# Semaphore baselines raised by one in the general attention path and for the output-store semaphore

A Trainium2 kernel in raw Bass, reviewed for correctness before it was run.

## The reference

~~~python
import numpy as np
import jax
import jax.numpy as jnp
def _softmax(x, axis=-1):
    return jax.nn.softmax(x, axis=axis)
def _gelu(x):
    return jax.nn.gelu(x, approximate=True)
def _silu(x):
    return jax.nn.silu(x)
def _sigmoid(x):
    return jax.nn.sigmoid(x)
def _layernorm(x, axis=-1, eps=1e-05):
    m = jnp.mean(x, axis=axis, keepdims=True)
    v = jnp.var(x, axis=axis, keepdims=True)
    return (x - m) / jnp.sqrt(v + eps)
def _scatter_add(tgt, idx, src, axis=0):
    return tgt.at[idx].add(src)
def _segment_sum(src, seg, n):
    return jax.ops.segment_sum(src, seg, n)
kernel_name = 'mk_flamingo_gated_d1_seqx_r8_ec2f2a'
def setup_inputs(seed: int=0):
    np.random.seed(seed)
    _w = jnp.asarray
    def _rec_inputs():
        import jax
        import jax.numpy as jnp
        _rk = jax.random.key(seed)
        x = -0.0003929 + 0.9999 * jax.random.normal(jax.random.fold_in(_rk, 1), (32, 56, 512), jnp.float32)
        _lenS = 56 - jax.random.randint(jax.random.fold_in(_rk, 7), (32,), 0, max(1, 56 // 4) + 1, jnp.int32)
        _lenS2 = 1500 - jax.random.randint(jax.random.fold_in(_rk, 8), (32,), 0, max(1, 1500 // 4) + 1, jnp.int32)
        _ctx_4096P = jax.random.normal(jax.random.fold_in(_rk, 11), (32, 16, 512), jnp.float32)
        _ctx_4096c = jax.random.dirichlet(jax.random.fold_in(_rk, 511), 0.3 * jnp.ones((16,), jnp.float32), (32, 1500))
        _ctx_4096t = jnp.einsum('bsk,bkd->bsd', _ctx_4096c, _ctx_4096P)
        _ctx_4096t = _ctx_4096t * jax.lax.rsqrt(jnp.mean(jnp.square(_ctx_4096t)) + 1e-12) * 0.953939
        ctx_4096 = 2.81802e-05 + 1.00001 * (_ctx_4096t + 0.3 * jax.random.normal(jax.random.fold_in(_rk, 611), (32, 1500, 512), jnp.float32))
        _validS = jnp.arange(56)[None, :] < _lenS[:, None]
        _validS2 = jnp.arange(1500)[None, :] < _lenS2[:, None]
        _causal = jnp.tril(jnp.ones((56, 56), dtype=bool))
        mask_SxS2_bk0 = jnp.logical_not(jnp.broadcast_to(_validS2[0:1, :], (56, 1500)))
        _g = jax.random.normal(jax.random.fold_in(_rk, 9001), (2, 1), jnp.float32)
        _g = jnp.sign(_g) * jnp.maximum(jnp.abs(_g), 1.0) + (_g == 0) * 1.0
        g_xattn = _g[0]
        g_ffn = _g[1]
        return (x, ctx_4096, mask_SxS2_bk0, g_xattn, g_ffn)
    x, ctx_4096, mask_SxS2_bk0, g_xattn, g_ffn = _rec_inputs()
    def _L0_xattn_setup():
        import jax, jax.numpy as jnp
        import numpy as np
        N_HEAD = 32
        D_MODEL = 512
        N_KV_GROUPS = 8
        D_HEAD = D_MODEL // N_HEAD
        H_PER_G = N_HEAD // N_KV_GROUPS
        KV_DIM = N_KV_GROUPS * D_HEAD
        B, S = (2, 256)
        key = jax.random.key(seed)
        ks = jax.random.split(key, 8)
        q = jax.random.normal(ks[0], (B, S, D_MODEL), dtype=jnp.float32)
        k = jax.random.normal(ks[1], (B, S, D_MODEL), dtype=jnp.float32)
        v = jax.random.normal(ks[2], (B, S, D_MODEL), dtype=jnp.float32)
        mask = jnp.tril(jnp.ones((S, S), dtype=bool))
        w_q = jax.random.uniform(ks[3], (D_MODEL, D_MODEL), dtype=jnp.float32) * 0.02
        w_k = jax.random.uniform(ks[4], (KV_DIM, D_MODEL), dtype=jnp.float32) * 0.02
        w_v = jax.random.uniform(ks[5], (KV_DIM, D_MODEL), dtype=jnp.float32) * 0.02
        w_out = jax.random.uniform(ks[6], (D_MODEL, D_MODEL), dtype=jnp.float32) * 0.02
        return {'q': q, 'k': k, 'v': v, 'w_q': w_q, 'w_k': w_k, 'w_v': w_v, 'w_out': w_out, 'mask': mask}
    _L0_xattn_all = _L0_xattn_setup()
    _L0_xattn_in = {k: v for k, v in _L0_xattn_all.items() if k in ('w_q', 'w_k', 'w_v', 'w_out')}
    del _L0_xattn_all
    def _L0_ffn_setup():
        import jax, jax.numpy as jnp
        import numpy as np
        B, S, D = (4, 256, 512)
        NUM_EXPERTS, TOP_K = (3, 2)
        def _expert_outputs(h, w1, b1, w2, b2):
            pre = jnp.einsum('bsd,edf->ebsf', h, w1) + b1[:, None, None, :]
            act = jnp.stack([jnp.tanh(pre[0]), jax.nn.gelu(pre[1], approximate=False), jax.nn.silu(pre[2])])
            return jnp.einsum('ebsf,efd->ebsd', act, w2) + b2[:, None, None, :]
        key = jax.random.key(seed)
        ks = jax.random.split(key, 8)
        scale_in = 1.0 / np.sqrt(D)
        scale_gate = 1.0 / np.sqrt(D + 1)
        return {'h': jax.random.normal(ks[0], (B, S, D), dtype=jnp.float32), 'gate_w': jax.random.uniform(ks[1], (D + 1, NUM_EXPERTS), minval=-scale_gate, maxval=scale_gate, dtype=jnp.float32), 'gate_b': jnp.zeros((NUM_EXPERTS,), dtype=jnp.float32), 'w1': jax.random.uniform(ks[2], (NUM_EXPERTS, D, D), minval=-scale_in, maxval=scale_in, dtype=jnp.float32), 'b1': jnp.zeros((NUM_EXPERTS, D), dtype=jnp.float32), 'w2': jax.random.uniform(ks[3], (NUM_EXPERTS, D, D), minval=-scale_in, maxval=scale_in, dtype=jnp.float32), 'b2': jnp.zeros((NUM_EXPERTS, D), dtype=jnp.float32)}
    _L0_ffn_all = _L0_ffn_setup()
    _L0_ffn_in = {k: v for k, v in _L0_ffn_all.items() if k in ('gate_w', 'gate_b', 'w1', 'b1', 'w2', 'b2')}
    del _L0_ffn_all
    return {'x': x, 'ctx_4096': ctx_4096, 'mask_SxS2_bk0': mask_SxS2_bk0, 'g_xattn': g_xattn, 'g_ffn': g_ffn, 'L0_xattn_w_q': _L0_xattn_in['w_q'], 'L0_xattn_w_k': _L0_xattn_in['w_k'], 'L0_xattn_w_v': _L0_xattn_in['w_v'], 'L0_xattn_w_out': _L0_xattn_in['w_out'], 'L0_ffn_gate_w': _L0_ffn_in['gate_w'], 'L0_ffn_gate_b': _L0_ffn_in['gate_b'], 'L0_ffn_w1': _L0_ffn_in['w1'], 'L0_ffn_b1': _L0_ffn_in['b1'], 'L0_ffn_w2': _L0_ffn_in['w2'], 'L0_ffn_b2': _L0_ffn_in['b2']}
def reference(x, ctx_4096, mask_SxS2_bk0, g_xattn, g_ffn, L0_xattn_w_q, L0_xattn_w_k, L0_xattn_w_v, L0_xattn_w_out, L0_ffn_gate_w, L0_ffn_gate_b, L0_ffn_w1, L0_ffn_b1, L0_ffn_w2, L0_ffn_b2):
    import jax
    import jax.numpy as jnp
    def _L0_xattn_ref(q, k, v, w_q, w_k, w_v, w_out, mask):
        import jax, jax.numpy as jnp
        import numpy as np
        N_HEAD = 32
        D_MODEL = 512
        N_KV_GROUPS = 8
        D_HEAD = D_MODEL // N_HEAD
        H_PER_G = N_HEAD // N_KV_GROUPS
        KV_DIM = N_KV_GROUPS * D_HEAD
        B, S = (2, 256)
        b, n, _ = q.shape
        s = k.shape[1]
        query = q @ w_q.T
        key = k @ w_k.T
        value = v @ w_v.T
        query = query.reshape(b, n, N_HEAD, D_HEAD).transpose(0, 2, 1, 3)
        query = query.reshape(b, N_KV_GROUPS, H_PER_G, n, D_HEAD)
        key = key.reshape(b, s, N_KV_GROUPS, D_HEAD).transpose(0, 2, 1, 3)
        value = value.reshape(b, s, N_KV_GROUPS, D_HEAD).transpose(0, 2, 1, 3)
        scores = jnp.einsum('bghnd,bgsd->bghns', query, key) / D_HEAD ** 0.5
        scores = jnp.where(mask, scores, jnp.finfo(scores.dtype).min)
        attention = jax.nn.softmax(scores, axis=-1)
        out = jnp.einsum('bghns,bgsd->bghnd', attention, value)
        out = out.transpose(0, 3, 1, 2, 4).reshape(b, n, D_MODEL)
        return out @ w_out.T
    def _L0_ffn_ref(h, gate_w, gate_b, w1, b1, w2, b2):
        import jax, jax.numpy as jnp
        import numpy as np
        B, S, D = (4, 256, 512)
        NUM_EXPERTS, TOP_K = (3, 2)
        def _expert_outputs(h, w1, b1, w2, b2):
            pre = jnp.einsum('bsd,edf->ebsf', h, w1) + b1[:, None, None, :]
            act = jnp.stack([jnp.tanh(pre[0]), jax.nn.gelu(pre[1], approximate=False), jax.nn.silu(pre[2])])
            return jnp.einsum('ebsf,efd->ebsd', act, w2) + b2[:, None, None, :]
        b, s, d = h.shape
        vision_len = int(s * 0.3)
        text_strength = jnp.mean(jnp.abs(h[:, vision_len:, :]), axis=(1, 2), keepdims=True)
        vision_strength = jnp.mean(jnp.abs(h[:, :vision_len, :]), axis=(1, 2), keepdims=True)
        modality_ratio = text_strength / (vision_strength + 1e-08)
        modality_ratio = jnp.broadcast_to(modality_ratio, (b, s, 1))
        router_input = jnp.concatenate([h, modality_ratio], axis=-1)
        gate_logits = router_input @ gate_w + gate_b
        gate_scores = jax.nn.softmax(gate_logits, axis=-1)
        top_val, top_idx = jax.lax.top_k(gate_scores, TOP_K)
        top_val = top_val / (jnp.sum(top_val, axis=-1, keepdims=True) + 1e-08)
        expert_out = _expert_outputs(h, w1, b1, w2, b2)
        moe_out = jnp.zeros_like(h)
        batch_idx = jnp.arange(b)
        for i in range(TOP_K):
            j = top_idx[:, 0, i]
            out_i = expert_out[j, batch_idx]
            moe_out = moe_out + top_val[..., i:i + 1] * out_i
        return moe_out
    x = x + jnp.tanh(g_xattn[0]) * _L0_xattn_ref(_layernorm(x, axis=-1), ctx_4096, ctx_4096, L0_xattn_w_q, L0_xattn_w_k, L0_xattn_w_v, L0_xattn_w_out, mask_SxS2_bk0)
    x = x + jnp.tanh(g_ffn[0]) * _L0_ffn_ref(_layernorm(x, axis=-1), L0_ffn_gate_w, L0_ffn_gate_b, L0_ffn_w1, L0_ffn_b1, L0_ffn_w2, L0_ffn_b2)
    return x
_drawn_inputs = setup_inputs
def setup_inputs(seed=0):
    import zlib
    import numpy as np
    out = dict(_drawn_inputs(seed))
    spreads = {'L0_ffn_gate_b': (0.0, 0.379), 'L0_ffn_b1': (0.0, 0.342), 'L0_ffn_b2': (0.0, 0.296)}
    factors = {'L0_xattn_w_q': 8.0, 'L0_xattn_w_k': 8.0, 'L0_xattn_w_out': 4.989}
    for name, (base, spread) in spreads.items():
        noise = np.random.default_rng([zlib.crc32(name.encode()), seed]).standard_normal(out[name].shape)
        drawn = base * np.exp(spread * noise) if base else spread * noise
        out[name] = jnp.asarray(drawn.astype(out[name].dtype))
    for name, factor in factors.items():
        out[name] = (out[name] * factor).astype(out[name].dtype)
    return out
~~~

## The kernel before

This version passed the check below.

Parts that the change does not touch are left out, as marked.

~~~python
from contextlib import ExitStack
import concourse.bass as bass
from concourse import mybir
ALU = mybir.AluOpType
ACT = mybir.ActivationFunctionType
AX = mybir.AxisListType
F32 = mybir.dt.float32
BF16 = mybir.dt.bfloat16
I32 = mybir.dt.int32
U8 = mybir.dt.uint8
P = 128
WIN = 32
S = P // WIN
LN_EPS = 1e-5
BIG = 1e30
PLAN = (
    [(f"S{b}", b, "this") for b in range(4)]
    + [("hT0", 4, "prev"), ("hT1", 5, "prev"), ("ctxT", 6, "next"), ("gate", 7, "prev"), ("K", 4, "next")]
    + [("up0", 5, "prev"), ("up1", 6, "prev"), ("PT0", 0, "this"), ("PT1", 1, "this"), ("up2", 7, "prev")]
    + [("O0", 0, "this"), ("O1", 1, "this"), ("PT2", 2, "this"), ("PT3", 3, "this"), ("up3", 4, "prev")]
    + [("O2", 2, "this"), ("O3", 3, "this"), ("up4", 5, "prev"), ("up5", 6, "prev"), ("V", 7, "next")]
    + [("xT0", 4, "next"), ("xT1", 5, "next"), ("rank", 6, "prev"), ("dn0", 7, "prev")]
# ... lines 23 to 26 left out
BANK = {item: bank for item, bank, _ in PLAN}
def flamingo_block(nc, x, ctx_rows, mask, g_attn, g_ffn, wq, wk, wv, wo, gate_w, gate_r, gate_b, w1, b1, w2, b2, out):
    TOK, DM = x.shape
    NBATCH, KEYS, _ = ctx_rows.shape
    NQ = TOK // NBATCH
    U = 2 * NQ
    DUOS = TOK // (2 * U)
    NB = NBATCH // DUOS
    KC = DM // P
    NG, DH, HG = 8, 16, 4
    J = NG // S
    HP = HG // 2
    OC = S * DH + S
    NE = 3
    VIS = int(NQ * 0.3)
    LAST = KEYS - WIN
# ... lines 43 to 53 left out
    class Turn:
# ... lines 55 to 57 left out
        def before(self, item, bank=None):
# ... lines 59 to 66 left out
            if self.kind == "mid":
                return (self.D - 1) * in_turn("mid", bank) + at
            at += (DUOS - 2) * in_turn("mid", bank)
            if self.kind == "last":
                return at
            return at + in_turn("last", bank)
    def over_turns(eng, body):
        body(Turn("lead", -1))
        body(Turn("first", 0))
        with eng.Fori(1, DUOS - 1) as D:
            body(Turn("mid", D))
        body(Turn("last", DUOS - 1))
        body(Turn("tail", DUOS))
    WINDOWS = KEYS // WIN
    OVERLAP = (WINDOWS + 1) * WIN - KEYS
# ... lines 82 to 85 left out
    with ExitStack() as stack:
        def sb(name, shape, dt=F32):
            return stack.enter_context(nc.sbuf_tensor(name, shape, dt))
        def sem(name):
            return stack.enter_context(nc.semaphore(name))
        bank = [stack.enter_context(nc.psum_tensor(f"bank{i}", [P, 512], F32)) for i in range(8)]
# ... lines 92 to 128 left out
        KB = sb("KB", [P, NB, NG, WIN])
        VB = sb("VB", [P, NB, J, OC])
# ... lines 131 to 136 left out
        QT = sb("QT", [P, NB, HG, NQ])
        top = sb("top", [U, NB, HP * J * S])
        probs = sb("probs", [U, NB, HP * J * S, WIN])
        PT = sb("PT", [P, NB, HP * J, U])
# ... lines 141 to 143 left out
        OT = sb("OT", [P, 2, HG, 2, NQ])
# ... lines 145 to 220 left out
        y_based = sem("y_based")
        y_stored = sem("y_stored")
        waits_carried = sem("waits_carried")
        g_loaded = sem("g_loaded")
        g_pe = sem("g_pe")
        g_act = sem("g_act")
        g_dve = sem("g_dve")
        g_cleared = sem("g_cleared")
        g_scaled = sem("g_scaled")
# ... lines 230 to 235 left out
        G_PE = 3 + 3 * NB
        G_ACT = 1 + 2 * NB
        G_DVE = 3 + 6 * NB
# ... lines 239 to 246 left out
        def _(sp):
            sp.dma_start(mask_sb[:], mask).then_inc(mask_loaded, 16)
            sp.dma_start(wk_sb[:], wk).then_inc(wkv_loaded, 16)
            sp.dma_start(wv_sb[:], wv).then_inc(wkv_loaded, 16)
            sp.dma_start(wq_sb[:], wq).then_inc(wq_loaded, 16)
            sp.wait_ge(verdict_ready, 1)
            start = sp.value_load(verdict_i[0:1, 0:1], min_val=0, max_val=LAST)
            flag = sp.value_load(verdict_i[0:1, 1:2], min_val=0, max_val=1)
            def body(turn):
                D = turn.D
                if turn.next:
                    N = D + 1
                    if turn.kind != "lead":
                        sp.wait_ge(ctx_read, N)
                        carried(sp)
                        sp.wait_ge(xn_ready, 2 * N)
                        carried(sp)
                    for b in range(NB):
                        sp.dma_start(ctx_sb[WIN * b:WIN * (b + 1), :],
                                     ctx_v[N, b, bass.ds(start, WIN), :]).then_inc(ctx_loaded, 16)
                    sp.dma_start(x_sb[:], x_v[N]).then_inc(x_loaded, 16)
                if turn.kind == "lead":
                    sp.dma_start(wo_sb[:], wo).then_inc(wo_loaded, 16)
                    sp.dma_start(w1_sb[:], w1).then_inc(w1_loaded, 16)
                    sp.dma_start(w2_sb[:], w2).then_inc(w2_loaded, 16)
                if turn.this:
                    if turn.kind != "first":
                        sp.wait_ge(ln2_stats, 2 * D)
                        carried(sp)
                    sp.dma_start(xr[:], x_v[D]).then_inc(xr_loaded, 16)
                    def window(n, first_key, last):
                        sp.wait_ge(g_pe, n * G_PE)
                        carried(sp)
                        for b in range(NB):
                            sp.dma_start(g_ctx[WIN * b:WIN * (b + 1), :],
                                         ctx_v[D, b, bass.ds(first_key, WIN), :]).then_inc(g_loaded, 16)
                    general(sp, flag, D, window)
                if turn.prev:
                    taken(sp, turn, "dn2")
                    carried(sp)
                    taken(sp, turn, "dn5")
                    carried(sp)
                    sp.dma_start(out_v[D - 1], y[:]).then_inc(y_stored, 16)
            over_turns(sp, body)
            sp.wait_ge(y_stored, 16 * DUOS)
        @block.gpsimd
        def _(pool):
            steps = [0]
            g = nc.gpsimd
            def made(ins):
                steps[0] += 1
                ins.then_inc(setup_pool, 1)
                pool.wait_ge(setup_pool, steps[0])
            def keep(t, op, fill, base, pattern, mult):
                made(g.affine_select(out=t, in_=t, compare_op=op, fill=fill, base=base, pattern=pattern,
                                     channel_multiplier=mult))
            g.iota(key_down, [[-1, KEYS]], base=KEYS, channel_multiplier=0, allow_small_or_imprecise_dtypes=True)
            made(g.iota(key_up, [[1, KEYS]], base=1, channel_multiplier=0, allow_small_or_imprecise_dtypes=True))
            g.memset(ident[:], 0.0)
            made(g.memset(pair_ident[:], 0.0))
            keep(ident[:], ALU.not_equal, 1.0, 0, [[-1, P]], 1)
            keep(pair_ident[:].rearrange("p (a q) -> p a q", a=2), ALU.not_equal, 1.0, 0, [[0, 2], [-1, NQ]], 1)
            for dst, src in ((b1_sb[:], b1), (gw_sb[:], gate_w), (gr_sb[:], gate_r.broadcast_to([U, NE])),
                             (gb_sb[:], gate_b.broadcast_to([U, NE])), (gains[:, 0:1], g_attn.broadcast_to([U, 1])),
                             (gains[:, 1:2], g_ffn.broadcast_to([U, 1])),
                             (b2_sb[:].rearrange("p e d -> p (e d)"), b2.broadcast_to([U, NE * DM]))):
                pool.dma_start(dst, src).then_inc(small_loaded, 16)
            g.memset(group_sel[:], 1.0)
            g.memset(s_sel[:], 1.0)
            g.memset(text_sel[:], 1.0 / ((NQ - VIS) * DM))
            g.memset(vision_sel[:], 1.0 / (VIS * DM))
            g.memset(first_sel[:], 0.0)
            g.memset(minus_half[:], -0.5)
            g.memset(eps_col[:], LN_EPS)
            g.memset(g_VB[:], 0.0)
            made(g.memset(VB[:], 0.0))
            keep(group_sel[:], ALU.is_ge, 0.0, 0, [[-DH, NG]], 1)
            keep(group_sel[:], ALU.is_ge, 0.0, DH - 1, [[DH, NG]], -1)
            keep(s_sel[:], ALU.is_ge, 0.0, 0, [[-WIN, S]], 1)
            keep(s_sel[:], ALU.is_ge, 0.0, WIN - 1, [[WIN, S]], -1)
            keep(text_sel[:], ALU.is_ge, 0.0, -VIS, [[-NQ, 2], [0, NQ]], 1)
            keep(text_sel[:], ALU.is_ge, 0.0, NQ - 1, [[NQ, 2], [0, NQ]], -1)
            keep(vision_sel[:], ALU.is_ge, 0.0, 0, [[-NQ, 2], [0, NQ]], 1)
            keep(vision_sel[:], ALU.is_ge, 0.0, VIS - 1, [[NQ, 2], [0, NQ]], -1)
            keep(first_sel[:], ALU.not_equal, 1.0, 0, [[-NQ, 2], [0, NQ]], 1)
            for values in (g_VB, VB):
                last = g.tensor_copy(values[:, :, :, S * DH:].rearrange("p b j s -> p (b j) s"),
                                     s_sel[:].unsqueeze(1).broadcast_to([P, NB * J, S]))
            last.then_inc(consts_ready, 1)
            pool.wait_ge(alive_ready, 1)
            def body(turn):
                D = turn.D
                if turn.next:
                    N = D + 1
                    pool.wait_ge(ln1_mean, 2 * N + 2)
                    g.tensor_tensor(ln1_r[:, 0, :], ln1_mv[:, :, 1], eps_col[:], ALU.add).then_inc(ln1_step, 1)
                    pool.wait_ge(ln1_step, 2 * N + 1)
                    g.tensor_tensor(ln1_r[:, 1, :], ln1_r[:, 0, :], minus_half[:], ALU.pow).then_inc(ln1_step, 1)
                    pool.wait_ge(ln1_step, 2 * N + 2)
                    g.tensor_tensor(ln1_r[:, 2, :], ln1_r[:, 1, :], alive[:].broadcast_to([U, 2]), ALU.mult).then_inc(ln1_rstd, 1)
                if turn.prev:
                    pool.wait_ge(coef_ready, D)
                    pool.wait_ge(y_stored, 16 * (D - 1))
                    for u in range(2):
                        for e in range(NE):
                            n = 10 * (D - 1) + 5 * u + 2 * e
                            g.tensor_tensor(b2_part[:, u, :], b2_sb[:, e, :], coef[:, u, e:e + 1].broadcast_to([U, DM]),
                                            ALU.mult).then_inc(b2_step, 1)
                            pool.wait_ge(b2_step, n + 1)
                            last = g.tensor_tensor(y[:, u, :], (x1 if e == 0 else y)[:, u, :], b2_part[:, u, :], ALU.add)
                            if e < NE - 1:
                                last.then_inc(b2_step, 1)
                                pool.wait_ge(b2_step, n + 2)
                        last.then_inc(y_based, 1)
                if turn.this:
                    for u in range(2):
                        pool.wait_ge(sums_inverted, 2 * D + u + 1)
                        for b in (2 * u, 2 * u + 1):
                            last = g.tensor_tensor(On[:, b],
                                                   O_sb[:, b, :, 0:S * DH].rearrange("p t (s d) -> p t s d", s=S),
                                                   O_rec[:, b].unsqueeze(3).broadcast_to([U, HP * J, S, DH]), ALU.mult)
                        last.then_inc(on_ready, 1)
                    for u in range(2):
                        pool.wait_ge(ln2_mean, 2 * D + u + 1)
                        g.tensor_tensor(ln2_r[:, u, 0:1], ln2_mv[:, u, 1:2], eps_col[:, 0:1], ALU.add).then_inc(ln2_step, 1)
                        pool.wait_ge(ln2_step, 2 * D + u + 1)
                        g.tensor_tensor(ln2_r[:, u, 1:2], ln2_r[:, u, 0:1], minus_half[:, 0:1], ALU.pow).then_inc(ln2_rstd, 1)
            over_turns(pool, body)
        @block.scalar
        def _(sca):
            a = nc.scalar
            sca.wait_ge(small_loaded, 16 * 7)
            a.activation(tanh_g[:], gains[:], ACT.Tanh).then_inc(gains_ready, 1)
            a.activation(b1_half[:], b1_sb[:, 2, :], ACT.Copy, scale=0.5).then_inc(gains_ready, 1)
            sca.wait_ge(gains_ready, 2)
            sca.wait_ge(verdict_ready, 1)
            flag = sca.value_load(verdict_i[0:1, 1:2], min_val=0, max_val=1)
            def body(turn):
                D = turn.D
                def exps(b):
                    taken(sca, turn, f"S{b}")
                    a.activation(probs[:, b], probs[:, b], ACT.Exp).then_inc(probs_ready, 1)
                def up(i, func, dst, bias, scale=1.0):
                    full(sca, turn, f"up{i}")
                    for m in range(2):
                        k = 2 * (i % 2) + m
                        ins = a.activation(dst[:, k, :], bank[BANK[f"up{i}"]][:, m * 2 * U:(m + 1) * 2 * U], func,
                                           bias=bias[:, k:k + 1], scale=scale)
                    return ins
                if turn.prev:
                    for u in range(2):
                        free = full(sca, turn, f"hT{u}")
                        a.activation(hT[:, :, u, :], bank[BANK[f"hT{u}"]][:, 0:KC * U].rearrange("p (k t) -> p k t", k=KC),
                                     ACT.Copy).then_inc(free, 1)
                if turn.next:
                    free = full(sca, turn, "ctxT")
                    a.activation(ctxT_sb[:].rearrange("p k n -> p (k n)"), bank[BANK["ctxT"]][:], ACT.Copy).then_inc(free, 1)
                if turn.this:
                    exps(0)
                    exps(1)
                if turn.prev:
                    for i in (0, 1):
                        up(i, ACT.Tanh, act[:, 0], b1_sb[:, 0, :]).then_inc(bank_free[BANK[f"up{i}"]], 1)
                if turn.this:
                    exps(2)
                    exps(3)
                if turn.prev:
                    sca.wait_ge(logits_ready, D)
                    a.activation(sc[:], sc[:], ACT.Exp).then_inc(gate_exp, 1)
                if turn.this:
                    def window(n, first_key, last):
                        sca.wait_ge(g_pe, n * G_PE + 1)
                        a.activation(g_ctxT[:].rearrange("p k n -> p (k n)"), bank[0][:], ACT.Copy).then_inc(g_act, 1)
                        for b in range(NB):
                            sca.wait_ge(g_dve, n * G_DVE + 3 + 6 * b + 4)
                            a.activation(g_decay[:], g_decay[:], ACT.Exp).then_inc(g_act, 1)
                            a.activation(probs[:, b], probs[:, b], ACT.Exp).then_inc(g_act, 1)
                    general(sca, flag, D, window)
                if turn.prev:
                    for i in (2, 3):
                        up(i, ACT.Gelu, act[:, 1], b1_sb[:, 1, :]).then_inc(bank_free[BANK[f"up{i}"]], 1)
                    for i in (4, 5):
                        up(i, ACT.Tanh, silu_t, b1_half, scale=0.5).then_inc(silu_tanh, 1)
                if turn.next:
                    for u in range(2):
                        free = full(sca, turn, f"xT{u}")
                        a.activation(xnT[:, u].rearrange("p k t -> p (k t)"), bank[BANK[f"xT{u}"]][:, 0:KC * U],
                                     ACT.Copy).then_inc(free, 1)
                    for u in range(2):
                        free = full(sca, turn, f"Q{u}")
                        a.activation(QT[:, 2 * u:2 * u + 2].rearrange("p b c q -> p c b q"),
                                     bank[BANK[f"Q{u}"]][:, 0:HG * U].rearrange("p (c b q) -> p c b q", c=HG, b=2),
                                     ACT.Copy, scale=DH ** -0.5).then_inc(free, 1)
                if turn.this:
                    for u in range(2):
                        free = full(sca, turn, f"OT{u}")
                        for b in range(2):
                            last = a.activation(OT[:, u, :, b, :],
                                                bank[BANK[f"OT{u}"]][:, b * HG * NQ:(b + 1) * HG * NQ].rearrange("p (c q) -> p c q", c=HG),
                                                ACT.Copy)
                        last.then_inc(free, 1)
                    for u in range(2):
                        sca.wait_ge(h_ready, 2 * D + u + 1)
                        a.activation(h_abs[:, u, :], h[:, u, :], ACT.Abs, accum_out=h_sum[:, u:u + 1]).then_inc(h_summed, 1)
            over_turns(sca, body)
        @block.vector
        def _(dve):
            v = nc.vector
            steps = [0]
            def step(ins):
                steps[0] += 1
                ins.then_inc(mask_step, 1)
                dve.wait_ge(mask_step, steps[0])
            dve.wait_ge(mask_loaded, 16)
            dve.wait_ge(setup_pool, 1)
            step(v.tensor_tensor(seen_at, mask_sb[:], key_down, ALU.mult))
            step(v.tensor_reduce(ends[:, 0:1], seen_at, AX.X, ALU.max))
            step(v.tensor_tensor(seen_at, mask_sb[:], key_up, ALU.mult))
            step(v.tensor_reduce(ends[:, 1:2], seen_at, AX.X, ALU.max))
            step(v.tensor_scalar(row_any[:], ends[:, 1:2], 0.0, None, ALU.is_gt))
            v.tensor_copy(row_any_bf[:], row_any[:])
            v.tensor_scalar(ends[:, 2:3], row_any[:], -1.0, None, ALU.mult)
            v.memset(verdict[:], 0.0).then_inc(ends_ready, 1)
            dve.wait_ge(ends_turned, 1)
            step(v.tensor_reduce(verdict[:, 0:3], bank[0][0:1, 0:3 * NQ].rearrange("p (e q) -> p e q", e=3), AX.X, ALU.max))
            step(v.tensor_scalar(verdict[:, 3:4], verdict[:, 0:1], -1.0, float(KEYS), ALU.mult, ALU.add))
            step(v.tensor_scalar(verdict[:, 4:5], verdict[:, 3:4], float(LAST), None, ALU.min))
            step(v.tensor_tensor(verdict[:, 5:6], verdict[:, 0:1], verdict[:, 1:2], ALU.add))
            step(v.tensor_scalar(verdict[:, 5:6], verdict[:, 5:6], float(-KEYS - WIN), None, ALU.add))
            step(v.tensor_scalar(verdict[:, 6:7], verdict[:, 2:3], 1.0, None, ALU.add))
            step(v.tensor_tensor(verdict[:, 5:6], verdict[:, 5:6], verdict[:, 6:7], ALU.max))
            step(v.tensor_scalar(verdict[:, 5:6], verdict[:, 5:6], 0.0, None, ALU.is_gt))
            v.tensor_copy(verdict_i[:, 0:1], verdict[:, 4:5])
            v.tensor_copy(verdict_i[:, 1:2], verdict[:, 5:6]).then_inc(verdict_ready, 1)
            v.tensor_copy(alive[:], bank[0][0:U, 4 * NQ:4 * NQ + 1]).then_inc(alive_ready, 1)
            dve.wait_ge(verdict_ready, 1)
            start = dve.value_load(verdict_i[0:1, 0:1], min_val=0, max_val=LAST)
            flag = dve.value_load(verdict_i[0:1, 1:2], min_val=0, max_val=1)
            def take_bias(dst, first_key):
# ... lines 486 to 506 left out
            def body(turn):
                D = turn.D
# ... lines 509 to 553 left out
                if turn.next:
                    N = D + 1
                    free = full(dve, turn, "K")
                    spread_keys(KB, bank[BANK["K"]]).then_inc(free, 1)
                    dve.wait_ge(x_loaded, 16 * (N + 1))
                    for u in range(2):
                        norm_stats(u, x_sb, ln1_st, ln1_mv, ln1_stats, ln1_mean, 2 * N + u + 1)
                if turn.this:
                    take_probs(0)
                    take_probs(1)
                    take_output(0)
                    take_output(1)
                    take_probs(2)
                    take_probs(3)
                if turn.next:
                    dve.wait_ge(ln1_rstd, N + 1)
                    for u in range(2):
                        v.tensor_scalar(xn[:, u, :], x_sb[:, u, :], ln1_mv[:, u, 0:1], ln1_r[:, 2, u:u + 1],
                                        ALU.subtract, ALU.mult).then_inc(xn_ready, 1)
                if turn.this:
                    take_output(2)
                    take_output(3)
                    taken(dve, turn, "O2")
                    taken(dve, turn, "O3")
                    carried(dve)
                    def window(n, first_key, last):
                        k = [0]
                        def gdo(ins, wait=True):
                            k[0] += 1
                            ins.then_inc(g_dve, 1)
                            if wait:
                                dve.wait_ge(g_dve, n * G_DVE + k[0])
                        if last:
                            take_bias(g_bias, first_key).then_inc(bias_ready, 1)
                            dve.wait_ge(bias_ready, D + 2)
                            gdo(v.memset(g_bias[:, 0:OVERLAP], -BIG))
                        else:
                            gdo(take_bias(g_bias, first_key))
                        dve.wait_ge(g_pe, n * G_PE + 2)
                        gdo(spread_keys(g_KB, bank[1]))
                        dve.wait_ge(g_pe, n * G_PE + 3)
                        gdo(spread_values(g_VB, bank[2]))
                        for b in range(NB):
                            src = bank[3][0:U, :].rearrange("p (t k) -> p t k", k=WIN)
                            dve.wait_ge(g_pe, n * G_PE + 3 + 3 * b + 1)
                            gdo(v.tensor_reduce(g_new[:], src, AX.X, ALU.max))
                            gdo(v.tensor_tensor(g_new[:], g_new[:], g_top[:, b, :], ALU.max))
                            gdo(v.tensor_tensor(g_decay[:], g_top[:, b, :], g_new[:], ALU.subtract))
                            v.tensor_copy(g_top[:, b, :], g_new[:])
                            gdo(v.tensor_tensor(probs[:, b], src, g_new[:].unsqueeze(2).broadcast_to([U, HP * J * S, WIN]),
                                                ALU.subtract))
                            dve.wait_ge(g_pe, n * G_PE + 3 + 3 * b + 2)
                            gdo(v.tensor_copy(PT[:, b].rearrange("p t q -> p (t q)"), bank[0][:, 0:HP * J * U]))
                            dve.wait_ge(g_act, n * G_ACT + 1 + 2 * b + 1)
                            for t in range(HP * J):
                                v.tensor_tensor(O_sb[:, b, t, 0:S * DH].rearrange("p (s d) -> p s d", s=S),
                                                O_sb[:, b, t, 0:S * DH].rearrange("p (s d) -> p s d", s=S),
                                                g_decay[:, S * t:S * (t + 1)].unsqueeze(2).broadcast_to([U, S, DH]), ALU.mult)
                            v.tensor_tensor(O_sb[:, b, :, S * DH:], O_sb[:, b, :, S * DH:],
                                            g_decay[:].rearrange("p (t s) -> p t s", s=S), ALU.mult).then_inc(g_scaled, 1)
                            dve.wait_ge(g_scaled, n * NB + b + 1)
                            dve.wait_ge(g_pe, n * G_PE + 3 + 3 * b + 3)
                            gdo(v.tensor_tensor(O_sb[:, b].rearrange("p t c -> p (t c)"), O_sb[:, b].rearrange("p t c -> p (t c)"),
                                                bank[1][0:U, 0:HP * J * OC], ALU.add))
                        carried(dve)
                        assert k[0] == G_DVE
                    with dve.If(flag > 0):
                        v.memset(g_top[:], -3e38)
                        v.memset(O_sb[:], 0.0).then_inc(g_cleared, 1)
                        dve.wait_ge(g_cleared, D + 1)
                        carried(dve)
                        with dve.Fori(0, WINDOWS) as c:
                            window(D * (WINDOWS + 1) + c, c * WIN, False)
                        window(D * (WINDOWS + 1) + WINDOWS, LAST, True)
                    for u in range(2):
                        v.reciprocal(O_rec[:, 2 * u:2 * u + 2].rearrange("p b t s -> p (b t) s"),
                                     O_sb[:, 2 * u:2 * u + 2, :, S * DH:].rearrange("p b t s -> p (b t) s")).then_inc(sums_inverted, 1)
                if turn.prev:
                    dve.wait_ge(gate_exp, D)
                    gstep(v.tensor_reduce(gt[:, 4, :], sc[:], AX.X, ALU.add))
                    gstep(v.reciprocal(gt[:, 5, :], gt[:, 4, :]))
                    gstep(v.tensor_tensor(sc[:], sc[:], gt[:, 5, :].unsqueeze(2).broadcast_to([U, 2, NE]), ALU.mult))
                    v.tensor_tensor(gt[:, 6, :], sc[:, :, 0], sc[:, :, 1], ALU.is_ge)
                    v.tensor_tensor(gt[:, 7, :], sc[:, :, 1], sc[:, :, 2], ALU.is_ge)
                    gstep(v.tensor_tensor(gt[:, 8, :], sc[:, :, 0], sc[:, :, 2], ALU.is_ge))
                    v.tensor_tensor(wins[:, :, 0], gt[:, 6, :], gt[:, 8, :], ALU.add)
                    v.tensor_tensor(wins[:, :, 1], gt[:, 7, :], gt[:, 6, :], ALU.subtract)
                    gstep(v.tensor_tensor(wins[:, :, 2], gt[:, 7, :], gt[:, 8, :], ALU.add))
                    v.tensor_scalar(wins[:, :, 1], wins[:, :, 1], 1.0, None, ALU.add)
                    gstep(v.tensor_scalar(wins[:, :, 2], wins[:, :, 2], -1.0, 2.0, ALU.mult, ALU.add))
                    v.tensor_scalar(rank_hot[:, :, 0, :], wins[:], 2.0, None, ALU.is_equal)
                    v.tensor_scalar(rank_hot[:, :, 1, :], wins[:], 1.0, None, ALU.is_equal).then_inc(ranks_ready, 1)
# ... lines 646 to 664 left out
                if turn.next:
                    free = full(dve, turn, "V")
                    spread_values(VB, bank[BANK["V"]]).then_inc(free, 1)
                if turn.prev:
                    free = full(dve, turn, "rank")
                    v.tensor_tensor(coef2[:], bank[BANK["rank"]][0:U, 0:4 * NE].rearrange("p (u r e) -> p u r e", u=2, r=2),
                                    best[:].unsqueeze(3).broadcast_to([U, 2, 2, NE]), ALU.mult).then_inc(free, 1)
                    taken(dve, turn, "rank")
                    v.tensor_tensor(coef[:], coef2[:, :, 0, :], coef2[:, :, 1, :], ALU.add).then_inc(coef_ready, 1)
                    dve.wait_ge(coef_ready, D)
                    for i in range(2 * NE):
                        down(i)
                if turn.this:
                    dve.wait_ge(xr_loaded, 16 * (D + 1))
                    for u in range(2):
                        free = full(dve, turn, f"W{u}")
                        v.scalar_tensor_tensor(x1[:, u, :], bank[BANK[f"W{u}"]][0:U, :], tanh_g[:, 0:1], xr[:, u, :],
                                               ALU.mult, ALU.add).then_inc(free, 1)
                        taken(dve, turn, f"W{u}")
                        norm_stats(u, x1, ln2_st, ln2_mv, ln2_stats, ln2_mean, 2 * D + u + 1)
                    for u in range(2):
                        dve.wait_ge(ln2_rstd, 2 * D + u + 1)
                        v.tensor_scalar(h[:, u, :], x1[:, u, :], ln2_mv[:, u, 0:1], ln2_r[:, u, 1:2],
                                        ALU.subtract, ALU.mult).then_inc(h_ready, 1)
                assert gate_steps[0] == GATE_STEPS * turn.prev
            GATE_STEPS = 19
            over_turns(dve, body)
        @block.tensor
        def _(pe):
            t = nc.tensor
            pe.wait_ge(setup_pool, 4)
            pe.wait_ge(ends_ready, 1)
            for e in range(3):
                t.transpose(bank[0][0:1, e * NQ:(e + 1) * NQ], ends[:, e:e + 1], ident[0:NQ, 0:NQ])
            t.matmul(bank[0][0:U, 4 * NQ:4 * NQ + 1], pair_ident[:], row_any_bf[:], start=True, stop=True).then_inc(ends_turned, 1)
            pe.wait_ge(verdict_ready, 1)
            flag = pe.value_load(verdict_i[0:1, 1:2], min_val=0, max_val=1)
            pe.wait_ge(alive_ready, 1)
            pe.wait_ge(consts_ready, 1)
            pe.wait_ge(bias_ready, 1)
            pe.wait_ge(wkv_loaded, 32)
            pe.wait_ge(wq_loaded, 16)
            pe.wait_ge(small_loaded, 16 * 7)
            def transposes(dst, src, rows):
                for k in range(KC):
                    last = t.transpose(dst[:, k * rows:(k + 1) * rows], src[:, k * P:(k + 1) * P], ident[0:rows, 0:rows])
                return last
            def chain(dst, pairs):
                for i, (left, right) in enumerate(pairs):
                    last = t.matmul(dst, left, right, start=i == 0, stop=i == len(pairs) - 1)
                return last
            def score_item(dst, bias, keys, b):
                t.matmul(dst[0:U, :].rearrange("p (t k) -> p t k", k=WIN), pair_ident[:],
                         bias[:].unsqueeze(1).broadcast_to([NQ, HP * J * S, WIN]), start=True, stop=False,
                         skip_group_check=True)
                for hp in range(HP):
                    for j in range(J):
                        c = (hp * J + j) * P
                        last = t.matmul(dst[0:U, c:c + P], QT[:, b, 2 * hp:2 * hp + 2, :].rearrange("p c q -> p (c q)"),
                                        keys[:, b, S * j:S * (j + 1), :], start=False, stop=True, skip_group_check=True)
                return last
# ... lines 726 to 742 left out
            def body(turn):
                D = turn.D
# ... lines 745 to 784 left out
                if turn.next:
                    N = D + 1
# ... lines 787 to 794 left out
                    for u in range(2):
                        chain(dst[0:U, u * NE:(u + 1) * NE], [(hT[:, k, u, :], gw_sb[:, k, :]) for k in range(KC)])
                    t.matmul(dst[0:U, 8:10], text_sel[:].rearrange("p a q -> p (a q)"), h_sum[:], start=True, stop=True)
                    done("gate", t.matmul(dst[0:U, 10:12], vision_sel[:].rearrange("p a q -> p (a q)"), h_sum[:],
                                          start=True, stop=True))
                if turn.next:
                    dst = item("K")
                    taken(pe, turn, "ctxT")
                    done("K", key_item(dst, ctxT_sb, ctx_read))
                if turn.prev:
                    pe.wait_ge(w1_loaded, 16)
                    do_up(0)
                    do_up(1)
                if turn.this:
                    do_probs(0)
                    do_probs(1)
                if turn.prev:
                    do_up(2)
                if turn.this:
                    do_output(0)
                    do_output(1)
                    do_probs(2)
                    do_probs(3)
                if turn.prev:
                    do_up(3)
                if turn.this:
                    do_output(2)
                    do_output(3)
                    def window(n, first_key, last):
                        pe.wait_ge(g_loaded, 16 * NB * (n + 1))
                        pe.wait_ge(g_dve, n * G_DVE)
                        transposes(bank[0], g_ctx, P).then_inc(g_pe, 1)
                        pe.wait_ge(g_act, n * G_ACT + 1)
                        key_item(bank[1], g_ctxT).then_inc(g_pe, 1)
                        value_item(bank[2], g_ctxT).then_inc(g_pe, 1)
                        pe.wait_ge(g_dve, n * G_DVE + 2)
                        for b in range(NB):
                            score_item(bank[3], g_bias, g_KB, b).then_inc(g_pe, 1)
                            pe.wait_ge(g_act, n * G_ACT + 1 + 2 * b + 2)
                            probs_item(bank[0], b).then_inc(g_pe, 1)
                            pe.wait_ge(g_dve, n * G_DVE + 3 + 6 * b + 5)
                            output_item(bank[1], g_VB, b).then_inc(g_pe, 1)
                    with pe.If(flag > 0):
                        for b in range(NB):
                            taken(pe, turn, f"O{b}")
                        carried(pe)
                        with pe.Fori(0, WINDOWS) as c:
                            window(D * (WINDOWS + 1) + c, c * WIN, False)
                        window(D * (WINDOWS + 1) + WINDOWS, LAST, True)
                if turn.prev:
                    do_up(4)
                    do_up(5)
                if turn.next:
                    dst = item("V")
                    taken(pe, turn, "ctxT")
                    done("V", value_item(dst, ctxT_sb))
                    for u in range(2):
                        dst = item(f"xT{u}")
                        pe.wait_ge(xn_ready, 2 * N + u + 1)
                        done(f"xT{u}", transposes(dst, xn[:, u, :], U))
                if turn.prev:
                    dst = item("rank")
                    pe.wait_ge(ranks_ready, D)
                    done("rank", t.matmul(dst[0:U, 0:4 * NE], first_sel[:].rearrange("p a q -> p (a q)"),
                                          rank_hot[:].rearrange("p u r e -> p (u r e)"), start=True, stop=True))
                    taken(pe, turn, "up0")
                    taken(pe, turn, "up1")
                    pe.wait_ge(w2_loaded, 16)
                    do_down(0)
                if turn.next:
                    for u in range(2):
# ... lines 866 to 898 left out
def kernel(**inputs):
# ... lines 900 to 905 left out
    B, NQ, DM = x.shape
    NG, HG, DH = 8, 4, 16
    KC = DM // P
# ... lines 909 to 930 left out
    args = [nc.dram_tensor(n, a.shape, mb.dt.from_np(a.dtype), kind="ExternalInput").ap() for n, a in arrays.items()]
    args.append(nc.dram_tensor("out", (B * NQ, DM), mb.dt.float32, kind="ExternalOutput").ap())
# ... lines 933 to 936 left out
~~~

## The change

Three progress semaphores, `g_pe`, `g_dve` and `y_stored`, are waited on with thresholds that are multiples of a per-window or per-duo count, so the first trip waits for zero. The change has the producing engine add one to each semaphore at the start and raises every threshold on it by one. Every wait, including the first, is then for a positive value that a real instruction supplies. The dataflow, buffers and arithmetic stay as they were.

~~~diff
--- before.py
+++ after.py
@@ -274,9 +274,9 @@
                         sp.wait_ge(ln2_stats, 2 * D)
                         carried(sp)
                     sp.dma_start(xr[:], x_v[D]).then_inc(xr_loaded, 16)
                     def window(n, first_key, last):
-                        sp.wait_ge(g_pe, n * G_PE)
+                        sp.wait_ge(g_pe, n * G_PE + 1)
                         carried(sp)
                         for b in range(NB):
                             sp.dma_start(g_ctx[WIN * b:WIN * (b + 1), :],
                                          ctx_v[D, b, bass.ds(first_key, WIN), :]).then_inc(g_loaded, 16)
@@ -286,10 +286,11 @@
                     carried(sp)
                     taken(sp, turn, "dn5")
                     carried(sp)
                     sp.dma_start(out_v[D - 1], y[:]).then_inc(y_stored, 16)
+            sp.sem_inc(y_stored, 1)
             over_turns(sp, body)
-            sp.wait_ge(y_stored, 16 * DUOS)
+            sp.wait_ge(y_stored, 16 * DUOS + 1)
         @block.gpsimd
         def _(pool):
             steps = [0]
             g = nc.gpsimd
@@ -345,9 +346,9 @@
                     pool.wait_ge(ln1_step, 2 * N + 2)
                     g.tensor_tensor(ln1_r[:, 2, :], ln1_r[:, 1, :], alive[:].broadcast_to([U, 2]), ALU.mult).then_inc(ln1_rstd, 1)
                 if turn.prev:
                     pool.wait_ge(coef_ready, D)
-                    pool.wait_ge(y_stored, 16 * (D - 1))
+                    pool.wait_ge(y_stored, 16 * (D - 1) + 1)
                     for u in range(2):
                         for e in range(NE):
                             n = 10 * (D - 1) + 5 * u + 2 * e
                             g.tensor_tensor(b2_part[:, u, :], b2_sb[:, e, :], coef[:, u, e:e + 1].broadcast_to([U, DM]),
@@ -414,12 +415,12 @@
                     sca.wait_ge(logits_ready, D)
                     a.activation(sc[:], sc[:], ACT.Exp).then_inc(gate_exp, 1)
                 if turn.this:
                     def window(n, first_key, last):
-                        sca.wait_ge(g_pe, n * G_PE + 1)
+                        sca.wait_ge(g_pe, n * G_PE + 2)
                         a.activation(g_ctxT[:].rearrange("p k n -> p (k n)"), bank[0][:], ACT.Copy).then_inc(g_act, 1)
                         for b in range(NB):
-                            sca.wait_ge(g_dve, n * G_DVE + 3 + 6 * b + 4)
+                            sca.wait_ge(g_dve, n * G_DVE + 3 + 6 * b + 5)
                             a.activation(g_decay[:], g_decay[:], ACT.Exp).then_inc(g_act, 1)
                             a.activation(probs[:, b], probs[:, b], ACT.Exp).then_inc(g_act, 1)
                     general(sca, flag, D, window)
                 if turn.prev:
@@ -451,8 +452,9 @@
             over_turns(sca, body)
         @block.vector
         def _(dve):
             v = nc.vector
+            dve.sem_inc(g_dve, 1)
             steps = [0]
             def step(ins):
                 steps[0] += 1
                 ins.then_inc(mask_step, 1)
@@ -581,29 +583,29 @@
                         def gdo(ins, wait=True):
                             k[0] += 1
                             ins.then_inc(g_dve, 1)
                             if wait:
-                                dve.wait_ge(g_dve, n * G_DVE + k[0])
+                                dve.wait_ge(g_dve, n * G_DVE + k[0] + 1)
                         if last:
                             take_bias(g_bias, first_key).then_inc(bias_ready, 1)
                             dve.wait_ge(bias_ready, D + 2)
                             gdo(v.memset(g_bias[:, 0:OVERLAP], -BIG))
                         else:
                             gdo(take_bias(g_bias, first_key))
-                        dve.wait_ge(g_pe, n * G_PE + 2)
+                        dve.wait_ge(g_pe, n * G_PE + 3)
                         gdo(spread_keys(g_KB, bank[1]))
-                        dve.wait_ge(g_pe, n * G_PE + 3)
+                        dve.wait_ge(g_pe, n * G_PE + 4)
                         gdo(spread_values(g_VB, bank[2]))
                         for b in range(NB):
                             src = bank[3][0:U, :].rearrange("p (t k) -> p t k", k=WIN)
-                            dve.wait_ge(g_pe, n * G_PE + 3 + 3 * b + 1)
+                            dve.wait_ge(g_pe, n * G_PE + 4 + 3 * b + 1)
                             gdo(v.tensor_reduce(g_new[:], src, AX.X, ALU.max))
                             gdo(v.tensor_tensor(g_new[:], g_new[:], g_top[:, b, :], ALU.max))
                             gdo(v.tensor_tensor(g_decay[:], g_top[:, b, :], g_new[:], ALU.subtract))
                             v.tensor_copy(g_top[:, b, :], g_new[:])
                             gdo(v.tensor_tensor(probs[:, b], src, g_new[:].unsqueeze(2).broadcast_to([U, HP * J * S, WIN]),
                                                 ALU.subtract))
-                            dve.wait_ge(g_pe, n * G_PE + 3 + 3 * b + 2)
+                            dve.wait_ge(g_pe, n * G_PE + 4 + 3 * b + 2)
                             gdo(v.tensor_copy(PT[:, b].rearrange("p t q -> p (t q)"), bank[0][:, 0:HP * J * U]))
                             dve.wait_ge(g_act, n * G_ACT + 1 + 2 * b + 1)
                             for t in range(HP * J):
                                 v.tensor_tensor(O_sb[:, b, t, 0:S * DH].rearrange("p (s d) -> p s d", s=S),
@@ -611,9 +613,9 @@
                                                 g_decay[:, S * t:S * (t + 1)].unsqueeze(2).broadcast_to([U, S, DH]), ALU.mult)
                             v.tensor_tensor(O_sb[:, b, :, S * DH:], O_sb[:, b, :, S * DH:],
                                             g_decay[:].rearrange("p (t s) -> p t s", s=S), ALU.mult).then_inc(g_scaled, 1)
                             dve.wait_ge(g_scaled, n * NB + b + 1)
-                            dve.wait_ge(g_pe, n * G_PE + 3 + 3 * b + 3)
+                            dve.wait_ge(g_pe, n * G_PE + 4 + 3 * b + 3)
                             gdo(v.tensor_tensor(O_sb[:, b].rearrange("p t c -> p (t c)"), O_sb[:, b].rearrange("p t c -> p (t c)"),
                                                 bank[1][0:U, 0:HP * J * OC], ALU.add))
                         carried(dve)
                         assert k[0] == G_DVE
@@ -691,8 +693,9 @@
             over_turns(dve, body)
         @block.tensor
         def _(pe):
             t = nc.tensor
+            pe.sem_inc(g_pe, 1)
             pe.wait_ge(setup_pool, 4)
             pe.wait_ge(ends_ready, 1)
             for e in range(3):
                 t.transpose(bank[0][0:1, e * NQ:(e + 1) * NQ], ends[:, e:e + 1], ident[0:NQ, 0:NQ])
@@ -821,19 +824,19 @@
                     do_output(2)
                     do_output(3)
                     def window(n, first_key, last):
                         pe.wait_ge(g_loaded, 16 * NB * (n + 1))
-                        pe.wait_ge(g_dve, n * G_DVE)
+                        pe.wait_ge(g_dve, n * G_DVE + 1)
                         transposes(bank[0], g_ctx, P).then_inc(g_pe, 1)
                         pe.wait_ge(g_act, n * G_ACT + 1)
                         key_item(bank[1], g_ctxT).then_inc(g_pe, 1)
                         value_item(bank[2], g_ctxT).then_inc(g_pe, 1)
-                        pe.wait_ge(g_dve, n * G_DVE + 2)
+                        pe.wait_ge(g_dve, n * G_DVE + 3)
                         for b in range(NB):
                             score_item(bank[3], g_bias, g_KB, b).then_inc(g_pe, 1)
                             pe.wait_ge(g_act, n * G_ACT + 1 + 2 * b + 2)
                             probs_item(bank[0], b).then_inc(g_pe, 1)
-                            pe.wait_ge(g_dve, n * G_DVE + 3 + 6 * b + 5)
+                            pe.wait_ge(g_dve, n * G_DVE + 4 + 6 * b + 5)
                             output_item(bank[1], g_VB, b).then_inc(g_pe, 1)
                     with pe.If(flag > 0):
                         for b in range(NB):
                             taken(pe, turn, f"O{b}")
~~~

## The check

The check is the build for the chip, then a run in the instruction-level simulator with its race detector on. The run must end, and the outputs must be finite and agree with the reference within bounds. The ways it can end:

A. it passes
B. a data race: two accesses to the same memory (SBUF, PSUM or DRAM) that nothing orders, a PSUM bank conflict among them
C. a semaphore race: a wait that different increments can meet, or an increment or clear that is not ordered with a wait and can change what the wait sees
D. deadlock or hang: instructions wait on each other for ever, whether the build finds the cycle, the simulator stops, or the run times out
E. NaN or inf turns up in an output or on the way
F. wrong values: finite, but they differ from the reference by more than the check allows
G. a read of memory that was never written or still holds another tile's data, or an access out of bounds
H. the build refuses the kernel: no space, an operand or instruction that the hardware rules do not allow, or a check of the builder such as low-precision accumulation
I. the chip stops the program with an error

## The review, before the run

Constants: TOK = 1792 and U = 112 give DUOS = 8 and NB = 4. WINDOWS = 46, so there are 47 windows per duo and n runs from 0 to 375. G_PE = 15, G_ACT = 9, G_DVE = 27.

**`g_pe`.** `pe.sem_inc(g_pe, 1)` is the first PE instruction and runs once, outside every loop. Window n then adds 15: transposes, keys, values, then score, probs and output for each b.
- SP waits `n * G_PE + 1`, the baseline plus all earlier windows, before overwriting `g_ctx`. At n = 0 only the `sem_inc` can supply it, because PE's next increment needs `g_loaded` from the DMAs SP has yet to issue.
- ScalarE waits `+ 2` (transposes). DVE waits `+ 3` (keys), `+ 4` (values) and `4 + 3b + 1/2/3` (score, probs, output). Each is the old value plus one.

**`g_dve`.** `dve.sem_inc(g_dve, 1)` leads the DVE block. `gdo` counts bias 1, keys 2, values 3, then six per b, and `assert k[0] == G_DVE` still counts only `gdo` calls.
- DVE's own wait is `n * G_DVE + k[0] + 1`.
- ScalarE waits `3 + 6 * b + 5`, which is the baseline plus the `probs` subtract at 3+6b+4.
- PE waits `n * G_DVE + 1` (previous window finished), `+ 3` (`g_KB`) and `4 + 6 * b + 5` (`PT`). All are shifted exactly once.
- DVE may run ahead of PE's first wait with its bias `gdo`. A single in-order producer running ahead of a `>=` wait already happened at every later window.

**`g_act`, `g_loaded`, `g_scaled`, `g_cleared`, `bias_ready`.** Neither increments nor thresholds change, and no baseline was added. A mixed shift would deadlock or release early; none is visible.

**`y_stored`.** SP adds 1 before `over_turns`, and each output DMA adds 16.
- Pool waits `16 * (D - 1) + 1`: 1 at D = 1, 17 at D = 2, up to 113 at D = 8. The last wait is 129 = 16·8 + 1.
- The value 17 needs the baseline and all sixteen completions, so a partly landed DMA cannot release Pool.
- Two stores cannot be in flight together. The next store follows `taken(sp, turn, "dn2")` and `"dn5"`, which follow the DVE writes to `y`. Those build on Pool's base writes, issued after Pool's wait for the previous store.
- The wait for 1 also precedes the first store by that chain. The `sem_inc` precedes the DMA issue on the same sequencer, so the increments are ordered.

**Deadlock.** No new increment sits behind a wait that depends on it. SP's is only behind `verdict_ready`. PE's and DVE's come first in their blocks.

**If the flag is zero.** The window waits never execute, and the two spare baselines have no waiter. Only `y_stored` then matters in the run.

**Ranges.** The maxima are `g_dve` 376·27+1 = 10153 and `g_pe` 5641. The largest count, `g_loaded` at 24064, is unchanged.

**Memory, shapes, numerics.** Banks 0–3, `g_ctx`, `probs`, `PT` and `O_sb` keep the same writer-to-reader edges. No operand, dtype or access pattern changes, so NaN, bounds errors and wrong values have no new source.

**Least trust: `sp.sem_inc(y_stored, 1)`.** The Trainium skill's DMA page (DMA: Bandwidth & Descriptors) says to dedicate a semaphore to DMA, have it at 0 at its first DMA use and wait for multiples of 16. Here it stands at 1, and the waits are 16k+1. The arithmetic is sound, but a builder or simulator that enforces that rule would refuse it. A detector that separates sequencer increments from DMA increments could also object. The ordering above should answer the second.

A smaller doubt is whether an omitted line waits on one of the three semaphores with an old threshold. The helpers called from the windows take banks and operands, and the call sites hold all the window waits.

Chances: A 0.74, B 0.02, C 0.08, D 0.03, E 0.01, F 0.01, G 0.01, H 0.08, I 0.02.

Forecast: A.

## The result

The version passed the check.

## Which parts matter

Each of these was run through the same check:

- the change without its part at lines 349 to 421 (from `pool.wait_ge(y_stored, 16 * (D - 1))`) of the kernel before: failed with a semaphore race ("SemaphoreRace: Pool (I-558) waits for semaphore $161 y_stored >= 96, which can be met part-way through SP (I-317) (incremented it to 97): on hardware the wait may pass before all of it has landed.")
- the change without its part at lines 455 to 594 (from `steps = [0]`) of the kernel before: passed the check
- the change without its part at lines 825 to 835 (from `pe.wait_ge(g_dve, n * G_DVE)`) of the kernel before: passed the check

## Why

**The output store decides the run.** `sp.sem_inc(y_stored, 1)` stands before `over_turns`, and each of the eight stores adds 16. After k complete stores the count is 16k + 1. Pool's `pool.wait_ge(y_stored, 16 * (D - 1) + 1)` therefore needs the baseline and every completion of the first D − 1 stores before it writes `y` again. SP's closing wait is `16 * DUOS + 1`, which is 129 and needs all eight stores.

The run without the part at lines 349 to 421 shows the small slip. Pool kept its old threshold while the baseline stayed in place. The reported wait for 96 is 16·6, so D = 7, the turn of kind "last", which the tail turn follows. The increment to 97 is 1 + 16·6, the sixth store, issued by SP at D = 6, the final trip of the middle loop. The value 96 is then 1 + 80 + 15: five stores and fifteen of the sixth store's sixteen increments. Pool could overwrite `y` while that store still reads it. The part also reverts two ScalarE waits, but the message names only `y_stored`.

**The attention windows check out on paper.** The baselines lead the PE and DVE blocks, so no wait stands before them. Window n adds 15 to `g_pe` and 27 to `g_dve`, and every printed threshold rises by exactly one.

**The check does not appear to run those windows.** Two runs with parts left out passed, and both should fail if a window ran.
- Without the part at lines 455 to 594, the `g_dve` baseline is gone. In window 0 with b = 0, ScalarE waits for `g_dve` at 8 before its two `Exp` instructions. PE waits for `g_act` at 3 before `probs_item`. DVE, after its `probs` subtract has made the count 7, waits for `g_pe` at 6 before the `PT` copy that would make it 8. ScalarE waits for DVE, DVE for PE, and PE for ScalarE.
- Without the part at lines 825 to 835, PE keeps its old `n * G_DVE + 2` with the baseline present. The baseline and the bias write together satisfy it, so `score_item` could read `g_KB` before `spread_keys` wrote it. The old `3 + 6 * b + 5` would likewise release `output_item` before the `PT` copy.

Both passing is best explained by `flag` being zero. The verdict code sets it only when the visible span exceeds 32 keys or some row sees no key. PE and DVE enter their windows under `If(flag > 0)`; the helper `general`, which the other two engines use, is among the lines left out.

**Not settled.** The thresholds of `g_pe` and `g_dve` rest on counting alone; no run shown here is known to set `flag`. The remaining parts were not removed one at a time. Removing `sp.sem_inc(y_stored, 1)` alone was not run; by the code, Pool at D = 1 would wait for 1 before writing the `y` that the first store needs. It is also not shown why the detector reported 96 and not an earlier trip, such as 16 at D = 2.

## On a chip

The Trainium skill's page on DMA bandwidth and descriptors says that a DMA semaphore must be 0 at its first DMA use and be waited on in multiples of 16; here `y_stored` starts at 1, and the simulator pass does not show how a chip treats that. The window path was probably not executed, so its raised thresholds are untested on a chip as well; this rests on the code and the two runs that passed with parts left out.

## The review in hindsight

The forecast was right. The step that decided it was the sentence that "17 needs the baseline and all sixteen completions, so a partly landed DMA cannot release Pool." That is the condition which the run without Pool's new threshold broke, at 96 against 97. The doubt about a baseline on a DMA semaphore was fair to raise; neither the builder nor the simulator refused it.

The review noted that with a zero flag only `y_stored` matters in the run, and the two passing runs support that reading. It did not go on to say that a pass would then be no evidence for the many `g_pe` and `g_dve` thresholds it had counted. That is a limit of the check; the counts themselves hold.

## What to carry to other kernels

When a baseline is added to a semaphore, raise every wait on it by the same amount. On a DMA semaphore with a baseline of one, a wait left one short can be met by fifteen of the sixteen increments of the last transfer it waits for. A baseline there also departs from the rule quoted under On a chip, that a DMA semaphore is 0 at its first DMA use, and this pass does not show that a chip accepts it. If a part of a change can be removed without effect on the check, ask whether the check executes that code at all, and count its thresholds by hand before trusting them.
